# A change to a kernel

A Trainium2 kernel in raw Bass. Each change is traced through the code before it is run; then its result is given, and at the end why.

## The inputs

The reference program's inputs, by name, type and shape:

~~~text
L0_attn_x: float32 [1, 4096, 256]
L0_attn_W_kqv: float32 [256, 768]
L0_ffn_gate_weight: float32 [64, 256]
L0_ffn_e_bias: float32 [64]
L0_ffn_w1: float32 [64, 128, 256]
L0_ffn_w2: float32 [64, 256, 128]
L0_ffn_w3: float32 [64, 128, 256]
L0_ffn_shared_gate: float32 [256, 256]
L0_ffn_shared_up: float32 [256, 256]
L0_ffn_shared_down: float32 [256, 256]
L0_c: float32 [1, 256]
L0_wmod: float32 [256, 1536]
L1_attn_w_q: float32 [16, 16, 16]
L1_attn_w_k: float32 [16, 16, 16]
L1_attn_w_v: float32 [16, 16, 16]
L1_ffn_Wq: float32 [256, 512]
L1_ffn_Wk: float32 [256, 512]
L1_ffn_Wv: float32 [256, 512]
L1_ffn_Wqa: float32 [256, 64]
L1_ffn_Wqb: float32 [64, 512]
L1_ffn_Wka: float32 [256, 64]
L1_ffn_Wkb: float32 [64, 512]
L1_ffn_Wg1a: float32 [256, 16]
L1_ffn_Wg1b: float32 [16, 512]
L1_ffn_bg1: float32 [512]
L1_ffn_Wg2a: float32 [256, 16]
L1_ffn_Wg2b: float32 [16, 512]
L1_ffn_bg2: float32 [512]
L1_ffn_We: float32 [256, 4]
L1_ffn_Wga: float32 [256, 64]
L1_ffn_Wgb: float32 [64, 512]
L1_ffn_norm_w: float32 [64]
L1_ffn_Wo: float32 [512, 256]
L1_c: float32 [1, 256]
L1_wmod: float32 [256, 1536]
~~~

## The kernel

This version passes the check below. Parts that the changes do not touch are left out, as marked.

~~~python
from contextlib import ExitStack, contextmanager
import concourse.bass as bass
from concourse import mybir
P = 128
T = 4096
D = 256
KD = D // P
NT = T // P
CH = 512
NC = T // CH
TC = CH // P
LN_EPS = 1e-5
# ... lines 13 to 25 left out
TOPK = 8
NGRP, GE, TOPG = 8, 8, 4
ROUTE_SCALE = 2.5
SLOTS = E * CAP
PAY = D + E
TAKEN = -1e30
SPARE = P
# ... lines 33 to 36 left out
    def sem(name):
        taken.append(nc.alloc_semaphore(prefix + name))
        return taken[-1]
# ... lines 40 to 42 left out
def hold(eng, semaphore, value, passed):
    eng.wait_ge(semaphore, value)
    eng.sem_inc(passed, 1)
def modulation(nc, mod, ident, identb, c_in, w_in):
    with ExitStack() as ctx:
        sb = lambda n, s, d=F32: ctx.enter_context(nc.sbuf_tensor("mod_" + n, s, d))
        sem = ctx.enter_context(fresh_semaphores(nc, "mod_"))
# ... lines 50 to 59 left out
        ps = [[ctx.enter_context(nc.psum_tensor(f"ps_mod{l}{n}", [P, CH], F32)) for n in range(3)] for l in range(2)]
        c_loaded, w_loaded, c_exped, ones_set, id_clear, wide_ready, mod_summed, dve_step, ident_set = (
            sem(n) for n in ("c_loaded", "w_loaded", "c_exped", "ones_set", "id_clear", "wide_ready", "mod_summed",
                             "dve_step", "ident_set"))
# ... lines 64 to 126 left out
HG = 4
NG = H0 // HG
NPR = HG // 2
# ... lines 130 to 132 left out
BIAS = 2
AUX = BIAS + 2 * NPR
LAID = AUX + NPART * HD0
KROWS = AUX + 3 * HD0
def norm_chunk(dve, step, passed, base, x, stats, aggr, rstd, h, scale, shift, order=lambda ap: ap, out=None):
    for j in range(TC):
        last = dve.bn_stats(stats[:, j, :], x[:, j, :])
# ... lines 140 to 142 left out
        last = dve.bn_aggr(aggr[:, j, :], stats[:, j, :])
# ... lines 144 to 150 left out
        last = dve.tensor_scalar(h[:, j, :], x[:, j, :], aggr[:, j, 0:1], rstd[:, j:j + 1], ALU.subtract, ALU.mult)
# ... lines 152 to 173 left out
        sb = lambda n, s, d=F32: ctx.enter_context(nc.sbuf_tensor("proj_" + n, s, d))
        pb = lambda n, s, d=F32: ctx.enter_context(nc.psum_tensor("proj_" + n, s, d))
        sem = ctx.enter_context(fresh_semaphores(nc, "proj_"))
# ... lines 177 to 185 left out
        w_loaded, aux_set = sem("w_loaded"), sem("aux_set")
        x_loaded = [sem(f"x_loaded{i}") for i in range(2)]
        norm_step, hT_summed, hT_copied, dve_passed, sp_passed = (
            sem(n) for n in ("norm_step", "hT_summed", "hT_copied", "dve_passed", "sp_passed"))
# ... lines 190 to 322 left out
    def __init__(self, eng, semaphore, base=0, passed=None, always=False):
        self.eng, self.semaphore, self.base, self.n, self.passed, self.always = eng, semaphore, base, 0, passed, always
# ... lines 325 to 331 left out
    def __init__(self, keep):
        sb = lambda n, s, d=F32: keep("route_" + n, s, d)
        ngt = TC * NGRP
        self.pay, self.tok = sb("pay", [P, TC, PAY]), sb("tok", [P, TC * D])
        self.o = [sb(f"o{g}", [P, CH]) for g in range(NG)]
        self.wr, self.bias = sb("wr", [P, KD, E]), sb("e_bias_wide", [P, E])
        self.rden, self.stats = sb("rden", [P, TC, H0]), sb("stats", [P, TC, 6])
        self.aggr, self.rstd = sb("aggr", [P, TC, 2]), sb("rstd", [P, TC])
        self.scores, self.biased = sb("scores", [P, TC, E]), sb("biased", [P, TC, E])
        self.hi, self.lo = sb("hi", [P, ngt, 4]), sb("lo", [P, ngt, 4])
        self.hi2, self.lo2, self.mid2 = sb("hi2", [P, ngt, 2]), sb("lo2", [P, ngt, 2]), sb("mid2", [P, ngt, 2])
        self.hi3, self.lo3, self.mid3 = sb("hi3", [P, ngt, 1]), sb("lo3", [P, ngt, 1]), sb("mid3", [P, ngt, 1])
        self.gsum, self.rank = sb("gsum", [P, TC, NGRP]), sb("rank", [P, TC, NGRP])
        self.ahead, self.tied = sb("ahead", [P, TC, NGRP, NGRP]), sb("tied", [P, TC, NGRP, NGRP])
        self.open, self.picked = (a[:, :, :, :].rearrange("p n g e -> p n (g e)") for a in (self.tied, self.ahead))
        self.best, self.mask, self.maskb = sb("best", [P, TC, TOPK]), sb("mask", [P, TC, E]), sb("maskb", [P, TC, E], BF16)
        self.wsum, self.ranks = sb("wsum", [P, TC]), sb("ranks", [P, 2, TC, E])
        self.key8, self.none8 = sb("key8", [P, TC, TOPK]), sb("none8", [P, TC, TOPK])
        self.now = sb("now", [P, TC, TOPK], I32)
        self.taken, self.first_row, self.spare = sb("taken", [P, E]), sb("first_row", [P, E]), sb("spare", [P, 1])
        self.below = sb("below", [P, NGRP, NGRP])
        self.prior, self.onesb = sb("prior", [P, P], BF16), sb("onesb", [P, P], BF16)
        self.power, self.eps = sb("power", [P, TC]), sb("eps", [P, TC])
# ... lines 355 to 367 left out
        last = dve.bn_stats(r.stats[:, j, :], x(j))
    link(last, held=True)
    for j in range(TC):
        last = dve.bn_aggr(r.aggr[:, j, :], r.stats[:, j, :])
# ... lines 372 to 378 left out
        last = eng.tensor_scalar(r.pay[:, j, 0:D], x(j), r.aggr[:, j, 0:1], r.rstd[:, j:j + 1], ALU.subtract, ALU.mult)
# ... lines 380 to 415 left out
        last = dve.max(out=r.best[:, n, :], in_=r.open[:, n, :])
    link(last, held=True)
    for n in range(TC):
        last = dve.match_replace(out=r.picked[:, n, :], in_to_replace=r.best[:, n, :], in_values=r.open[:, n, :],
                                 imm_value=TAKEN)
# ... lines 421 to 445 left out
        last = dve.max(out=r.key8[:, n, :], in_=r.picked[:, n, :])
# ... lines 447 to 490 left out
    block, row = c + ahead // NG, ahead % NG
# ... lines 492 to 504 left out
        sb = lambda n, s, d=F32: ctx.enter_context(nc.sbuf_tensor("attn_" + n, s, d))
        pb = lambda n, s, d=F32: ctx.enter_context(nc.psum_tensor("attn_" + n, s, d))
        sem = ctx.enter_context(fresh_semaphores(nc, "attn_"))
# ... lines 508 to 511 left out
        zeros = sb("zeros", [P, PAY])
# ... lines 513 to 524 left out
        score_ready, exp_done, pv_done, o_copied, sp_passed, pool_passed, dve_passed = (
            sem(n) for n in ("score_ready", "exp_done", "pv_done", "o_copied", "sp_passed", "pool_passed", "dve_passed"))
        zeros_set, cleared, w_loaded, const_set = (sem(n) for n in ("zeros_set", "cleared", "w_loaded", "const_set"))
# ... lines 528 to 901 left out
    bias = slopes[:, None] * (np.arange(T, dtype=np.float32) - np.float32(T - 1))[None, :]
# ... lines 903 to 907 left out
        rest = bias[h].copy()
# ... lines 909 to 916 left out
        sb = lambda n, s, d=F32: ctx.enter_context(nc.sbuf_tensor("disp_" + n, s, d))
        pb = lambda n, s, d=F32: ctx.enter_context(nc.psum_tensor("disp_" + n, s, d))
        sem = ctx.enter_context(fresh_semaphores(nc, "disp_"))
# ... lines 920 to 925 left out
        part = [sb(f"part{m}", [P, 2, D]) for m in range(2)]
# ... lines 927 to 1086 left out
        sb = lambda n, s, d=F32: ctx.enter_context(nc.sbuf_tensor("exp_" + n, s, d))
        pb = lambda n, s, d=F32: ctx.enter_context(nc.psum_tensor("exp_" + n, s, d))
        sem = ctx.enter_context(fresh_semaphores(nc, "exp_"))
# ... lines 1090 to 1102 left out
        w13_loaded, w2_loaded, x_loaded, y_stored = (
            [sem(f"{n}{i}") for i in range(2)] for n in ("w13_loaded", "w2_loaded", "x_loaded", "y_stored"))
        (sp_passed, dve_passed, xT_summed, xT_copied, h_summed, gated, h_done, y_summed, y_copied, w_picked) = (
            sem(n) for n in ("sp_passed", "dve_passed", "xT_summed", "xT_copied", "h_summed", "gated", "h_done",
                             "y_summed", "y_copied", "w_picked"))
# ... lines 1108 to 1129 left out
                def load_x(e, i):
                    sp.dma_start(x[i][:, :, :], x_rows[bass.ds(e * CAP, CAP), :].rearrange("(c p) d -> p c d", p=P)
                                 ).then_inc(x_loaded[i], 16)
# ... lines 1133 to 1240 left out
SCALE1 = 1.0 / 16.0
# ... lines 1242 to 1248 stand in the diff
        sem = ctx.enter_context(fresh_semaphores(nc, "ra_"))
        kT, vals = sb("kT", [P, KD, T]), sb("vals", [P, NT, D])
# ... lines 1251 to 1253 left out
        rows, total = ([sb(f"{n}{i}", s) for i in range(2)] for n, s in (("rows", [P, TOPK, D]), ("total", [P, D])))
# ... lines 1255 to 1258 left out
        row = [sb(f"row{i}", [P, T]) for i in range(2)]
# ... lines 1260 to 1263 left out
        part, most, rinv = sb("part", [P, T // BLK]), sb("most", [P, 1]), sb("rinv", [P, 1])
        o_sb = sb("o_sb", [P, D])
        psS = [pb(f"psS{i}", [P, BLK]) for i in range(2)]
# ... lines 1267 to 1273 stand in the diff
                             "rot_step", "v_summed", "v_copied"))
        (mask_step, s_summed, s_copied, s_masked, top_ready, exped, t_turned, t_copied, o_summed, o_read, step) = (
# ... lines 1276 to 1278 left out
        blocks = lambda s: s // TC + 1
# ... lines 1280 to 1285 stand in the diff
                sp.dma_start(w[:, :, :, :], w_blocks).then_inc(w_loaded, 16)
                for c in range(NC):
                    if c:
# ... lines 1289 to 1294 stand in the diff
                pool.wait_ge(mask_step, 1)
# ... lines 1296 to 1577 left out
HL = 8
DK = 64
KDV = HL * DK
NE = 4
GC = P // 2
NPAIR = HL // 2
NS = 1 + NE
QSCALE = DK ** -0.5
GSCALE = 1.0 / 16.0
# ... lines 1587 to 1593 stand in the diff
        sem = ctx.enter_context(fresh_semaphores(nc, "low_"))
        w, we = sb("w", [P, KD, 2, P]), sb("we", [P, KD, NE])
# ... lines 1596 to 1601 stand in the diff
        free = sb("free", [P, NT])
        maskT = [sb(f"maskT{i}", [NE, CH]) for i in range(2)]
# ... lines 1604 to 1608 left out
        w_loaded = sem("w_loaded")
        hT_stored, low_stored, m2_stored, mask_stored = (
            [sem(f"{n}{i}") for i in range(2)] for n in ("hT_stored", "low_stored", "m2_stored", "mask_stored"))
        (norm_step, dve_passed, sp_passed, hT_summed, hT_copied, low_summed, low_copied, e_summed, e_copied, tri_step,
         centered, exped, step, turned, tcopied, same_summed, same_masked) = (
# ... lines 1614 to 1639 stand in the diff
                pool.memset(cen[:, :], 1.0).then_inc(tri_step, 1)
                pool.wait_ge(tri_step, 2)
                pool.affine_select(out=tri[:, :], in_=tri[:, :], compare_op=ALU.is_ge, fill=0.0, base=0,
                                   pattern=[[1, P]], channel_multiplier=-1).then_inc(tri_step, 1)
                pool.affine_select(out=cen[:, :], in_=cen[:, :], compare_op=ALU.is_ge, fill=0.0, base=GC - 1,
# ... lines 1645 to 1650 stand in the diff
                    act.wait_ge(hT_stored[i], 16 * t)
                    for k in range(KD):
                        act.wait_ge(hT_summed, KD * (c + 1) + k + 1)
# ... lines 1654 to 1667 stand in the diff
                    act.wait_ge(turned, c + 1)
                    if c >= 2:
                        act.wait_ge(mask_stored[c % 2], 16 * (c // 2))
                    act.activation(maskT[c % 2][:, :], psM[0:NE, :], ACT.Copy).then_inc(tcopied, 1)
            @block.vector
            def _(dve):
# ... lines 1674 to 1696 left out
                for c in range(NC):
# ... lines 1698 to 1700 left out
                    for x, what in enumerate((tri, cen)):
                        last = dve.tensor_tensor(m2[c % 2][:, :, x, :], psS[:, :, :],
# ... lines 1703 to 1705 left out
            def _(pe):
# ... lines 1707 to 1730 left out
                for c in range(NC):
# ... lines 1732 to 1739 left out
                    for j in range(TC):
# ... lines 1741 to 1758 stand in the diff
        ls = two("ls", [P, 3, KDV])
        eg, egn = sb("eg", [P, 2, KDV]), sb("egn", [P, 2, KDV])
        kx, q2s = sb("kx", [P, HL, DK]), sb("q2s", [P, KDV])
        kmx, ksum = sb("kmx", [P, HL]), sb("ksum", [P, HL])
# ... lines 1763 to 1775 stand in the diff
        oT = sb("oT", [P, NPAIR, P])
        ob = two("ob", [P, D])
# ... lines 1778 to 1780 left out
        NKV = NPAIR * NS * DK
# ... lines 1782 to 1789 stand in the diff
         ke_ready, qe_ready, feats_turned, feats_copied, scores_summed, scores_masked, dec_summed,
         dec_exped, kv_summed, kv_read, state_set, state_done, intra_inter, squared, ms_ready, eps_added, rms_ready, o_read,
# ... lines 1792 to 1798 left out
        Z1, Z2, ZG, K2, Q2, V, G1, G2, K1, Q1 = range(10)
        NP = 10
        def run(eng, prologue, iteration, epilogue):
# ... lines 1802 to 1810 left out
            epilogue((NT - 1, n // 2, 1))
# ... lines 1812 to 1830 stand in the diff
                    sp.dma_start(out[bass.ds(m * P, P), :], ob[i][:, :]).then_inc(stored[i], 16)
                def iteration(nxt, cur, prv):
                    if nxt is not None and not (isinstance(cur[0], int) and cur[0] == NT - 2):
                        hold(sp, scores_masked, 4 * (cur[0] + 1), sp_passed)
                        hold(sp, qe_ready, cur[0] + 1, sp_passed)
# ... lines 1836 to 1843 stand in the diff
            @block.gpsimd
            def _(pool):
# ... lines 1846 to 1854 left out
                pool.tensor_scalar(rwq[:, :], erw[:, :], QSCALE, None, ALU.mult).then_inc(const_set, 1)
                def expert_mask(m):
                    return emask[:, bass.ds(m, 1), :].rearrange("p a e -> p (a e)")
# ... lines 1858 to 1864 stand in the diff
                                                  emr[i][:, :, :], ALU.mult)
                    last.then_inc(qe_ready, 1)
                def half_masks(tile):
                    m, _, i = tile
                    pool.tensor_tensor(cme[i][:, :, :], expert_mask(m).unsqueeze(2).to_broadcast([P, NE, 2]),
                                       halves[:, :].unsqueeze(1).to_broadcast([P, NE, 2]), ALU.mult).then_inc(cme_ready, 1)
                def keys(tile):
                    m, _, i = tile
                    hold(pool, sparse_ready, 2 * m + 1, pool_passed)
                    for e in range(NE):
# ... lines 1875 to 1882 stand in the diff
                    hold(pool, ms_ready, m + 1, pool_passed)
                    pool.tensor_tensor(ms[:, :], ms[:, :], eps[:, :], ALU.add).then_inc(eps_added, 1)
                    hold(pool, eps_added, m + 1, pool_passed)
                    pool.tensor_tensor(ms[:, :], ms[:, :], power[:, :], ALU.pow).then_inc(rms_ready, 1)
# ... lines 1887 to 1896 stand in the diff
            def _(act):
                def copy_feats(tile):
                    m, _, i = tile
                    for x in range(4):
# ... lines 1901 to 1906 stand in the diff
                    act.wait_ge(gate_ready, m)
                    act.activation(zb[:, 2, :], psP[:, 0, :], ACT.Copy).then_inc(gate_copied, 1)
# ... lines 1909 to 1934 left out
                def exps(tile):
# ... lines 1936 to 1939 left out
                    act.activation(ls[i][:, 2, :], ls[i][:, 2, :], ACT.Exp).then_inc(sig_ready, 1)
                    act.wait_ge(projected, NP * m + G2 + 1)
                    act.activation(eg[:, :, :], psP[:, :, :], ACT.Exp, scale=GSCALE).then_inc(g_exped, 1)
                    act.activation(egn[:, :, :], psP[:, :, :], ACT.Exp, scale=-GSCALE).then_inc(g_exped, 1)
                def square(tile):
                    m, _, i = tile
# ... lines 1946 to 1951 stand in the diff
                    else:
# ... lines 1953 to 1976 stand in the diff
                    dve.wait_ge(squared, m + 1)
                    dve.tensor_reduce(ms[:, :], sq[:, :, :], AX, ALU.add).then_inc(ms_ready, 1)
                def add_bias(tile):
                    m, _, i = tile
                    for x, item in enumerate((Z1, Z2)):
                        dve.wait_ge(projected, NP * m + item + 1)
# ... lines 1983 to 1994 left out
                def center(tile):
# ... lines 1996 to 2000 left out
                    dve.tensor_tensor(kx[:, :, :], keys, kmx[:, :].unsqueeze(2).to_broadcast([P, HL, DK]),
                                      ALU.subtract).then_inc(k_centered, 1)
                def mask_scores(tile, kind):
                    m, _, i = tile
# ... lines 2005 to 2011 stand in the diff
                    m, _, i = tile
                    dve.wait_ge(lz_step, 3 * m + 3)
                    dve.scalar_tensor_tensor(out=ls[i][:, :, :], in0=zb[:, :, :], scalar=0.0, in1=lz[:, :, :],
                                             op0=ALU.min, op1=ALU.subtract).then_inc(ls_ready, 1)
                def output(tile):
                    m, h, i = tile
                    dve.wait_ge(y_summed, m + 1)
# ... lines 2019 to 2026 stand in the diff
                    dve.wait_ge(intra_inter, m)
# ... lines 2028 to 2034 stand in the diff
                def add_to_states(tile):
                    m, _, i = tile
                    dve.wait_ge(kv_summed, m + 1)
# ... lines 2038 to 2044 stand in the diff
                                      dec[:, :, :, 1].unsqueeze(3).to_broadcast([P, NPAIR, NS, DK]), ALU.mult
                                      ).then_inc(state_done, 1)
# ... lines 2047 to 2101 left out
                    output(tile)
# ... lines 2103 to 2115 stand in the diff
                        G1: (q2_scaled, m + 1), G2: (v_copied, m + 1), K1: (g_exped, 2 * m + 2),
# ... lines 2117 to 2134 stand in the diff
                    pe.wait_ge(dense_ready, 2 * m + 2)
# ... lines 2136 to 2248 left out
def program(nc, x, w_kqv, c0, wmod0, w_router, e_bias, w_gate, w_up, w_down, w13, w2t, c1, wmod1, w_rope, cos_t,
            sin_t, w_low, w_experts, w_qkv, w_lora_up, b_g1, b_g2, norm_w, w_o, k_aux, q_aux, out):
    dram = lambda name, shape, dt=F32: nc.dram_tensor(name, shape, dt).ap()
    with ExitStack() as whole:
        keep = lambda ctx, n, s, d=F32: ctx.enter_context(nc.sbuf_tensor(n, s, d))
        mod = [keep(whole, f"mod{l}", [P, 6, D]) for l in range(2)]
        ident, identb = keep(whole, "ident", [P, P]), keep(whole, "identb", [P, P], BF16)
        xres = keep(whole, "xres", [P, NT, D])
# ... lines 2257 to 2261 left out
        x_rows, y_rows = dram("x_rows", (SLOTS, PAY)), dram("y_rows", (SLOTS + SPARE, D))
        project_heads(nc, xres, mod[0], ident, x, w_kqv, q_laid, k_laid, v_aug, k_aux, q_aux)
        slots = keep(whole, "slots", [P, NT, TOPK], I32)
        with ExitStack() as ctx:
            r = Routing(lambda n, s, d: keep(ctx, n, s, d))
            bias_attention(nc, q_laid, k_laid, m_rows, v_aug, x_rows, y_rows, hT_rows, xres, mod[0], ident, r, slots,
# ... lines 2268 to 2295 stand in the diff
    import numpy as np
# ... lines 2297 to 2300 left out
    low, up, qkv = gla_weights(inputs)
    cos_t, sin_t = rope_tables()
    k_aux, q_aux = bias_constants()
    laid_out = dict(
        x=get("L0_attn_x"), w_kqv=get("L0_attn_W_kqv"), c0=by_column(get("L0_c")), wmod0=get("L0_wmod"),
        w_router=get("L0_ffn_gate_weight").T, e_bias=get("L0_ffn_e_bias"), w_gate=get("L0_ffn_shared_gate").T,
        w_up=get("L0_ffn_shared_up").T, w_down=get("L0_ffn_shared_down").T, w13=expert_weights(get("L0_ffn_w1"), get("L0_ffn_w3")),
        w2t=get("L0_ffn_w2").transpose(0, 2, 1),
        c1=by_column(get("L1_c")), wmod1=get("L1_wmod"),
        w_rope=rope_weights(get("L1_attn_w_q"), get("L1_attn_w_k"), get("L1_attn_w_v")), cos_t=cos_t, sin_t=sin_t,
        w_low=low, w_experts=get("L1_ffn_We"), w_qkv=qkv, w_lora_up=up, b_g1=get("L1_ffn_bg1"),
        b_g2=get("L1_ffn_bg2"), norm_w=get("L1_ffn_norm_w"), w_o=get("L1_ffn_Wo"), k_aux=k_aux, q_aux=q_aux)
# ... lines 2313 to 2321 left out
~~~

## The check

Each version is built for the chip and then run in the instruction-level simulator with its race detector on. The run must end, and the outputs must be finite and agree with the reference within bounds. A version can fail by a data race, a semaphore race, a deadlock, NaN or inf, wrong values, a read of memory that it has not written, or a refusal by the build. The simulator fills memory that was never written with NaN and refuses most reads of bytes that still belong to an earlier tile.

## Change 1, to the kernel above

~~~diff
--- before.py
+++ after.py
@@ -1242,7 +1242,7 @@
 MASKED = -1e38
 BLK = CH
 AHEAD1 = TC + 2
-def rope_attention(nc, xres, slots, y_rows, mod_before, mod, ident, w_blocks, cos_t, sin_t):
+def rope_attention(nc, xres, slots, y_rows, mod_before, mod, ident, w_blocks, cos_t, sin_t, x_mid):
     with ExitStack() as ctx:
         sb = lambda n, s, d=F32: ctx.enter_context(nc.sbuf_tensor("ra_" + n, s, d))
         pb = lambda n, s, d=F32: ctx.enter_context(nc.psum_tensor("ra_" + n, s, d))
@@ -1267,7 +1267,7 @@
         psT = [pb(f"psT{i}", [P, BLK]) for i in range(2)]
         psO = [pb(f"psO{i}", [P, D]) for i in range(2)]
         psR = [pb(f"psR{i}", [P, CH]) for i in range(2)]
-        w_loaded, t_loaded = sem("w_loaded"), sem("t_loaded")
+        w_loaded, t_loaded, x_stored = sem("w_loaded"), sem("t_loaded"), sem("x_stored")
         gathered = [sem(f"gathered{i}") for i in range(2)]
         (rows_read, sum_step, norm_step, hT_summed, hT_copied, ab_summed, ab_read, rot_step, v_summed, v_copied) = (
             sem(n) for n in ("rows_read", "sum_step", "norm_step", "hT_summed", "hT_copied", "ab_summed", "ab_read",
@@ -1280,6 +1280,11 @@
         before = lambda s: sum(blocks(n) for n in range(s))
         plain = lambda s: before(s) - s
         following = lambda s: s // TC + 1 if s // TC + 1 < NC else None
+        added = lambda s: 2 * min(s + 2, NT) + 3 * (s + 1)
+        def store_rows(sp, c):
+            sp.wait_ge(step, added(c * TC + TC - 1))
+            tiles = slice(c * TC, (c + 1) * TC)
+            sp.dma_start(x_mid[:, tiles, :], xres[:, tiles, :]).then_inc(x_stored, 16)
         with nc.Block() as block:
             @block.sync
             def _(sp):
@@ -1289,6 +1294,11 @@
                         sp.wait_ge(ab_read, NAB * c)
                     for buf, src in ((cos, cos_t), (sin, sin_t)):
                         sp.dma_start(buf[:, :, :], src[:, :, c * CH:(c + 1) * CH]).then_inc(t_loaded, 16)
+                    if c >= 3:
+                        store_rows(sp, c - 3)
+                for c in range(NC - 3, NC):
+                    store_rows(sp, c)
+                sp.wait_ge(x_stored, 16 * NC)
             @block.gpsimd
             def _(pool):
                 pool.memset(mask[:, :], 0.0).then_inc(mask_step, 1)
@@ -1587,7 +1597,17 @@
 EPS1 = 1e-5
 LORA, GLR = 64, 16
 LOW_Q, LOW_K, LOW_GATE, LOW_G1, LOW_G2 = (0, 0), (0, 64), (1, 0), (1, 64), (1, 96)
-def low_rank(nc, xres, mod, ident, hT_d, low_d, m2_d, emT_d, emask, erw, tri, cen, w_low, w_e):
+UP_Z, UP_GATE, UP_K, UP_Q, UP_GK, UP_Q_LOW = range(6)
+UPS = 6
+LOW_STORES = 12 * 16
+class GlaWeights:
+    def __init__(self, keep):
+        self.qkv = [keep("gw_qkv" + n, [P, 3, KD, KDV], F32R) for n in ("_high", "_low")]
+        self.up = keep("gw_up", [P, UPS, KDV], F32R)
+        self.cen = keep("gw_cen", [P, P], F32R)
+        self.wo, self.bias, self.nw = keep("gw_wo", [P, NPAIR, D], F32), keep("gw_bias", [P, 2, KDV], F32), keep("gw_nw", [P, 1], F32)
+def low_rank(nc, xres, mod, ident, hT_d, lz_d, lg_d, m2_d, emT_d, emask, erw, tri, cen, w_low, w_e, gw, w_qkv, w_up, biases,
+             norm_w, w_o):
     with ExitStack() as ctx:
         sb = lambda n, s, d=F32: ctx.enter_context(nc.sbuf_tensor("low_" + n, s, d))
         pb = lambda n, s, d=F32: ctx.enter_context(nc.psum_tensor("low_" + n, s, d))
@@ -1596,6 +1616,8 @@
         h = [sb(f"h{i}", [P, TC, D]) for i in range(2)]
         hT = [sb(f"hT{i}", [P, KD, CH]) for i in range(2)]
         low = [sb(f"low{i}", [P, 2, CH]) for i in range(2)]
+        lowh, lowl = ([sb(f"{n}{i}", [P, 2, CH], F32R) for i in range(2)] for n in ("lowh", "lowl"))
+        qkv, up = sb("qkv", [P, 3, KD, KDV]), sb("up", [P, UPS, KDV])
         stats, aggr, rstd = sb("stats", [P, TC, 6]), sb("aggr", [P, TC, 2]), sb("rstd", [P, TC])
         logits = sb("logits", [P, NT, NE])
         probs, most, total = sb("probs", [P, NT, NE]), sb("most", [P, NT]), sb("total", [P, NT])
@@ -1614,26 +1636,46 @@
             sem(n) for n in ("norm_step", "dve_passed", "sp_passed", "hT_summed", "hT_copied", "low_summed",
                              "low_copied", "e_summed", "e_copied", "tri_step", "centered", "exped", "step", "turned",
                              "tcopied", "same_summed", "same_masked"))
+        g_loaded, low_high, low_parts, pool_passed, w_high, w_parts = (
+            sem(n) for n in ("g_loaded", "low_high", "low_parts", "pool_passed", "w_high", "w_parts"))
         with nc.Block() as block:
             @block.sync
             def _(sp):
                 sp.dma_start(w[:, :, :, :], w_low).then_inc(w_loaded, 16)
                 sp.dma_start(we[:, :, :], w_e.rearrange("(k p) n -> p k n", p=P)).then_inc(w_loaded, 16)
+                for dst, src in ((qkv[:, :, :, :], w_qkv), (up[:, :, :], w_up),
+                                 (gw.wo[:, :, :], w_o.rearrange("(a p) d -> p a d", p=P)),
+                                 (gw.bias[:, 0, :], biases[0].partition_broadcast(P)),
+                                 (gw.bias[:, 1, :], biases[1].partition_broadcast(P)),
+                                 *((gw.nw[rows, :], norm_w.rearrange("(d o) -> d o", o=1))
+                                   for rows in (slice(0, DK), slice(DK, P)))):
+                    sp.dma_start(dst, src).then_inc(g_loaded, 16)
                 with sp.Fori(0, NC // 2) as t:
                     for i in range(2):
                         c = 2 * t + i
                         hold(sp, hT_copied, KD * (c + 1), sp_passed)
                         sp.dma_start(hT_d[:, :, bass.ds(c * CH, CH)], hT[i][:, :, :]).then_inc(hT_stored[i], 16)
-                        hold(sp, low_copied, 2 * (c + 1), sp_passed)
-                        sp.dma_start(low_d[:, :, bass.ds(c * CH, CH)], low[i][:, :, :]).then_inc(low_stored[i], 16)
+                        hold(sp, low_parts, c + 1, sp_passed)
+                        n = bass.ds(c * CH, CH)
+                        high, rest = lowh[i], lowl[i]
+                        for g, r in ((0, LOW_G1[1]), (1, LOW_G2[1])):
+                            for x, part in enumerate((high, rest, high)):
+                                sp.dma_start(lz_d[g, x * GLR:(x + 1) * GLR, n],
+                                             part[r:r + GLR, 1, :].bitcast(F32)).then_inc(low_stored[i], 16)
+                        for x, ((b, r), (first, second)) in enumerate(((LOW_GATE, (high, rest)), (LOW_K, (rest, high)),
+                                                                       (LOW_Q, (high, rest)))):
+                            for y, part in enumerate((first, second)):
+                                sp.dma_start(lg_d[y * LORA:(y + 1) * LORA, x, n],
+                                             part[r:r + LORA, b, :].bitcast(F32)).then_inc(low_stored[i], 16)
                 for c in range(NC):
                     sp.wait_ge(tcopied, c + 1)
                     sp.dma_start(emT_d[:, c * CH:(c + 1) * CH], maskT[c % 2][:, :]).then_inc(mask_stored[c % 2], 16)
                     sp.wait_ge(same_masked, c + 1)
                     sp.dma_start(m2_d[:, c * TC:(c + 1) * TC, :, :], m2[c % 2][:, :, :, :]).then_inc(m2_stored[c % 2], 16)
                 for i in range(2):
-                    for done in (hT_stored, low_stored, m2_stored, mask_stored):
+                    for done in (hT_stored, m2_stored, mask_stored):
                         sp.wait_ge(done[i], 16 * NC // 2)
+                    sp.wait_ge(low_stored[i], LOW_STORES * NC // 2)
             @block.gpsimd
             def _(pool):
                 pool.memset(tri[:, :], 1.0).then_inc(tri_step, 1)
@@ -1645,6 +1687,21 @@
                                    pattern=[[0, P]], channel_multiplier=-1).then_inc(tri_step, 1)
                 pool.wait_ge(tri_step, 4)
                 pool.tensor_tensor(cen[:, :], tri[:, :], cen[:, :], ALU.subtract).then_inc(tri_step, 1)
+                with pool.Fori(0, NC // 2) as t:
+                    for i in range(2):
+                        c = 2 * t + i
+                        hold(pool, low_high, c + 1, pool_passed)
+                        hold(pool, low_stored[i], LOW_STORES * t, pool_passed)
+                        pool.tensor_tensor(lowl[i][:, :, :], low[i][:, :, :], lowh[i][:, :, :].bitcast(F32),
+                                           ALU.subtract).then_inc(low_parts, 1)
+                hold(pool, w_high, 3, pool_passed)
+                pool.tensor_tensor(gw.qkv[1][:, :, :, :], qkv[:, :, :, :], gw.qkv[0][:, :, :, :].bitcast(F32),
+                                   ALU.subtract).then_inc(w_parts, 1)
+                for n, (rows, blocks) in enumerate(((slice(0, P), slice(UP_GK, UPS)), (slice(2 * GLR, 3 * GLR), slice(UP_Z, UP_Z + 1)),
+                                                    (slice(DK + 2 * GLR, DK + 3 * GLR), slice(UP_Z, UP_Z + 1)))):
+                    hold(pool, w_parts, n + 1, pool_passed)
+                    pool.tensor_tensor(gw.up[rows, blocks, :], up[rows, blocks, :], gw.up[rows, blocks, :].bitcast(F32),
+                                       ALU.subtract).then_inc(w_parts, 1)
             @block.scalar
             def _(act):
                 def copies(c, t, i, another):
@@ -1654,14 +1711,21 @@
                         act.activation(hT[i][:, k, :], psT[k][:, :], ACT.Copy).then_inc(hT_copied, 1)
                     if another:
                         sqrt_chunk(act, norm_step, NORM_STEPS * (c + 1), rstd)
-                    act.wait_ge(low_stored[i], 16 * t)
+                    act.wait_ge(low_stored[i], LOW_STORES * t)
                     for m in range(2):
                         act.wait_ge(low_summed, 2 * c + m + 1)
                         act.activation(low[i][:, m, :], psL[m][:, :], ACT.Copy).then_inc(low_copied, 1)
+                    act.wait_ge(low_copied, 2 * (c + 1))
+                    act.activation(lowh[i][:, :, :], low[i][:, :, :], ACT.Copy).then_inc(low_high, 1)
                     act.wait_ge(e_summed, c + 1)
                     act.activation(logits[:, bass.ds(c * TC, TC), :], psE[:, :, :], ACT.Copy).then_inc(e_copied, 1)
                 sqrt_chunk(act, norm_step, 0, rstd)
                 chunk_pairs(copies)(act)
+                act.wait_ge(g_loaded, 112)
+                act.wait_ge(tri_step, 5)
+                act.activation(gw.qkv[0][:, :, :, :], qkv[:, :, :, :], ACT.Copy).then_inc(w_high, 1)
+                act.activation(gw.up[:, :, :], up[:, :, :], ACT.Copy).then_inc(w_high, 1)
+                act.activation(gw.cen[:, :], cen[:, :], ACT.Copy).then_inc(w_high, 1)
                 act.wait_ge(centered, 1)
                 act.activation(probs[:, :, :], probs[:, :, :], ACT.Exp).then_inc(exped, 1)
                 for c in range(NC):
@@ -1741,18 +1805,19 @@
                         cols = maskT[c % 2][:, j * P:(j + 1) * P]
                         mm = pe.matmul(psS[:, j, :], cols, cols, start=True, stop=True)
                     mm.then_inc(same_summed, 1)
-def linear_attention(nc, xres, mod, ident, hT_d, low_d, m2_d, emT_d, emask, erw, tri, cen, w_qkv, w_up, biases, norm_w, w_o, out):
+def linear_attention(nc, space, mod, ident, x_mid, hT_d, lz_d, lg_d, m2_d, emT_d, emask, erw, tri, gw, out):
     with ExitStack() as ctx:
         sb = lambda n, s, d=F32: ctx.enter_context(nc.sbuf_tensor("gla_" + n, s, d))
         pb = lambda n, s, d=F32: ctx.enter_context(nc.psum_tensor("gla_" + n, s, d))
         sem = ctx.enter_context(fresh_semaphores(nc, "gla_"))
         two = lambda n, s: [sb(f"{n}{i}", s) for i in range(2)]
-        wqkv = sb("wqkv", [P, 3, KD, KDV])
-        wup = sb("wup", [P, 2, KDV])
-        wo = sb("wo", [P, NPAIR, D])
-        bias = sb("bias", [P, 2, KDV])
-        nw = sb("nw", [P, 1])
-        hc, lc, m2c = two("hc", [P, KD, P]), two("lc", [P, 2, P]), two("m2c", [P, 2, P])
+        two_r = lambda n, s: [sb(f"{n}{i}", s, F32R) for i in range(2)]
+        wqkv, wup, cen, wo, bias, nw = gw.qkv, gw.up, gw.cen, gw.wo, gw.bias, gw.nw
+        hc, m2s = two("hc", [P, KD, P]), two("m2s", [P, P])
+        lcz, lcg, m2g = two_r("lcz", [P, P]), two_r("lcg", [P, 3, P]), two_r("m2g", [P, P])
+        hch, hcl = sb("hch", [P, KD, P], F32R), sb("hcl", [P, KD, P], F32R)
+        lsh, lsl = sb("lsh", [P, 2, KDV], F32R), sb("lsl", [P, 2, KDV], F32R)
+        xr = two("xr", [P, D])
         halves = sb("halves", [P, 2])
         zb = sb("zb", [P, 3, KDV])
         lz = sb("lz", [P, 3, KDV])
@@ -1763,13 +1828,17 @@
         rwq = sb("rwq", [P, NT])
         v, kg1, gs = two("v", [P, KDV]), two("kg1", [P, KDV]), two("gs", [P, KDV])
         qg1, kg2, qg2 = sb("qg1", [P, KDV]), sb("kg2", [P, KDV]), sb("qg2", [P, KDV])
-        ke = two("ke", [P, NE, KDV])
+        flat = space[:, :, :].rearrange("p n d -> p (n d)")
+        ke = [flat[:, i * NE * KDV:(i + 1) * NE * KDV].rearrange("p (e d) -> p e d", e=NE) for i in range(2)]
         emr = two("emr", [P, NE, P])
         cme = two("cme", [P, NE, 2])
         ftT = sb("ftT", [P, 4, NPAIR, P])
         qeT = sb("qeT", [P, NPAIR, NE, P])
         a1, a2 = sb("a1", [P, HL, P]), sb("a2", [P, HL, P])
-        s_end, s_mid = sb("s_end", [P, NPAIR, NS, DK]), sb("s_mid", [P, NPAIR, NS, 2, DK])
+        n_mid, n_end = NPAIR * NS * 2 * DK, NPAIR * NS * DK
+        states = flat[:, 2 * NE * KDV:2 * NE * KDV + n_mid + n_end]
+        s_mid = states[:, 0:n_mid].rearrange("p (a e x d) -> p a e x d", a=NPAIR, e=NS, x=2)
+        s_end = states[:, n_mid:n_mid + n_end].rearrange("p (a e d) -> p a e d", a=NPAIR, e=NS)
         dec = sb("dec", [P, NPAIR, NS, 2])
         sq, on = sb("sq", [P, HL, DK]), sb("on", [P, HL, DK])
         ms, power, eps = (sb(n, [P, HL]) for n in ("ms", "power", "eps"))
@@ -1782,8 +1851,10 @@
         kv = psS[:, 0:NKV].rearrange("p (a e d) -> p a e d", a=NPAIR, e=NS)
         pdec = psS[:, NKV:NKV + NPAIR * NS * 2].rearrange("p (a e c) -> p a e c", a=NPAIR, e=NS)
         psO = pb("psO", [P, HL, DK])
-        w_loaded = sem("w_loaded")
         loaded = [sem(f"loaded{i}") for i in range(2)]
+        x_loaded = [sem(f"x_loaded{i}") for i in range(2)]
+        h_high, h_low, ls_high, ls_low = (sem(n) for n in ("h_high", "h_low", "ls_high", "ls_low"))
+        LD = 7 * 16
         stored = [sem(f"stored{i}") for i in range(2)]
         (sp_passed, pool_passed, const_set, halves_step, projected, biased, gate_copied, lz_step, ls_ready, k_centered,
          k_exped, k_step, q2_scaled, v_copied, g_exped, sig_ready, dense_ready, sparse_ready, gate_ready, cme_ready,
@@ -1812,19 +1883,19 @@
         with nc.Block() as block:
             @block.sync
             def _(sp):
-                for dst, src in ((wqkv[:, :, :, :], w_qkv), (wup[:, :, :], w_up),
-                                 (wo[:, :, :], w_o.rearrange("(a p) d -> p a d", p=P)),
-                                 (bias[:, 0, :], biases[0].partition_broadcast(P)),
-                                 (bias[:, 1, :], biases[1].partition_broadcast(P)),
-                                 *((nw[rows, :], norm_w.rearrange("(d o) -> d o", o=1))
-                                   for rows in (slice(0, DK), slice(DK, P)))):
-                    sp.dma_start(dst, src).then_inc(w_loaded, 16)
                 def load(tile):
                     m, _, i = tile
                     sp.dma_start(hc[i][:, :, :], hT_d[:, :, bass.ds(m * P, P)]).then_inc(loaded[i], 16)
-                    sp.dma_start(lc[i][:, :, :], low_d[:, :, bass.ds(m * P, P)]).then_inc(loaded[i], 16)
-                    sp.dma_start(m2c[i][:, :, :], m2_d[:, bass.ds(m, 1), :, :].rearrange("p a x t -> p (a x) t")).then_inc(loaded[i], 16)
+                    for g in range(2):
+                        sp.dma_start(lcz[i][g * DK:g * DK + 3 * GLR, :].bitcast(F32),
+                                     lz_d[g, :, bass.ds(m * P, P)]).then_inc(loaded[i], 16)
+                    sp.dma_start(lcg[i][:, :, :].bitcast(F32), lg_d[:, :, bass.ds(m * P, P)]).then_inc(loaded[i], 16)
+                    for x, dst in enumerate((m2s[i][:, :], m2g[i][:, :].bitcast(F32))):
+                        sp.dma_start(dst, m2_d[:, bass.ds(m, 1), x, :].rearrange("p a t -> p (a t)")).then_inc(loaded[i], 16)
                     sp.dma_start(emr[i][:, :, :], emT_d[:, bass.ds(m * P, P)].partition_broadcast(P)).then_inc(loaded[i], 16)
+                def load_x(tile):
+                    m, _, i = tile
+                    sp.dma_start(xr[i][:, :], x_mid[:, bass.ds(m, 1), :].rearrange("p a d -> p (a d)")).then_inc(x_loaded[i], 16)
                 def store(tile):
                     m, _, i = tile
                     hold(sp, y_ready, m + 1, sp_passed)
@@ -1836,8 +1907,12 @@
                         load((cur[0] + 2, cur[1] + 1, cur[2]))
                     if prv is not None:
                         store(prv)
+                        if nxt is not None:
+                            load_x(nxt)
                 load((0, 0, 0))
                 load((1, 0, 1))
+                load_x((0, 0, 0))
+                load_x((1, 0, 1))
                 run(sp, lambda tile: None, iteration, store)
                 for i in range(2):
                     sp.wait_ge(stored[i], 16 * NT // 2)
@@ -1858,7 +1933,7 @@
                 def queries(tile):
                     m, h, i = tile
                     hold(pool, feats_copied, 4 * m + 4, pool_passed)
-                    hold(pool, loaded[i], 64 * (h + 1), pool_passed)
+                    hold(pool, loaded[i], LD * (h + 1), pool_passed)
                     hold(pool, intra_inter, m, pool_passed)
                     for b in range(NPAIR):
                         last = pool.tensor_tensor(qeT[:, b, :, :], ftT[:, 3, b, :].unsqueeze(1).to_broadcast([P, NE, P]),
@@ -1875,8 +1950,21 @@
                         last = pool.tensor_tensor(ke[i][:, e, :], kg2[:, :],
                                                   emask[:, bass.ds(m, 1), e].to_broadcast([P, KDV]), ALU.mult)
                     last.then_inc(ke_ready, 1)
+                def split_h(tile):
+                    m, _, i = tile
+                    hold(pool, h_high, m + 1, pool_passed)
+                    pool.tensor_tensor(hcl[:, :, :], hc[i][:, :, :], hch[:, :, :].bitcast(F32),
+                                       ALU.subtract).then_inc(h_low, 1)
+                def split_ls(tile):
+                    m, _, i = tile
+                    for x in range(2):
+                        hold(pool, ls_high, 2 * m + x + 1, pool_passed)
+                        pool.tensor_tensor(lsl[:, x, :], ls[i][:, x, :], lsh[:, x, :].bitcast(F32),
+                                           ALU.subtract).then_inc(ls_low, 1)
                 def prologue(tile):
+                    split_h(tile)
                     half_masks(tile)
+                    split_ls(tile)
                     keys(tile)
                 def root(tile):
                     m, _, i = tile
@@ -1887,10 +1975,12 @@
                 def iteration(nxt, cur, prv):
                     if prv is not None:
                         root(prv)
+                    if nxt is not None:
+                        split_h(nxt)
                     queries(cur)
                     if nxt is not None:
                         half_masks(nxt)
-                    if nxt is not None:
+                        split_ls(nxt)
                         keys(nxt)
                 run(pool, prologue, iteration, root)
             @block.scalar
@@ -1901,6 +1991,16 @@
                         act.wait_ge(feats_turned, 4 * m + x + 1)
                         act.activation(ftT[:, x, :, :].rearrange("p a t -> p (a t)"), psW[x % 2][:, :], ACT.Copy
                                        ).then_inc(feats_copied, 1)
+                def split_h(tile):
+                    m, h, i = tile
+                    act.wait_ge(loaded[i], LD * (h + 1))
+                    act.wait_ge(projected, NP * m)
+                    act.activation(hch[:, :, :], hc[i][:, :, :], ACT.Copy).then_inc(h_high, 1)
+                def split_ls(tile):
+                    m, _, i = tile
+                    act.wait_ge(ls_ready, m + 1)
+                    for x in range(2):
+                        act.activation(lsh[:, x, :], ls[i][:, x, :], ACT.Copy).then_inc(ls_high, 1)
                 def log_sigmoids(tile, cur):
                     m, _, i = tile
                     act.wait_ge(projected, NP * m + ZG + 1)
@@ -1946,6 +2046,8 @@
                     act.wait_ge(intra_inter, m + 1)
                     act.activation(sq[:, :, :], psO[:, :, :], ACT.Square, scale=DK ** -0.5).then_inc(squared, 1)
                 def iteration(nxt, cur, prv):
+                    if nxt is not None:
+                        split_h(nxt)
                     copy_feats(cur)
                     if nxt is not None:
                         log_sigmoids(nxt, cur)
@@ -1953,24 +2055,24 @@
                         decays(cur)
                     if nxt is not None:
                         q2_and_v(nxt)
+                        split_ls(nxt)
                     if prv is not None:
                         copy_o(prv)
                     if nxt is not None:
                         exps(nxt)
                     square(cur)
                 def prologue(tile):
+                    split_h(tile)
                     log_sigmoids(tile, None)
                     q2_and_v(tile)
+                    split_ls(tile)
                     exps(tile)
                 def epilogue(tile):
                     copy_o(tile)
                 run(act, prologue, iteration, epilogue)
             @block.vector
             def _(dve):
-                for state in (s_end, s_mid):
-                    last = dve.memset(state[:], 0.0)
-                last.then_inc(state_done, 1)
-                dve.wait_ge(w_loaded, 112)
+                dve.memset(states, 0.0).then_inc(state_done, 1)
                 dve.tensor_scalar(wo[:, :, :], wo[:, :, :], nw[:, 0:1], None, ALU.mult).then_inc(wo_set, 1)
                 def mean_square(tile):
                     m, _, i = tile
@@ -2005,7 +2107,7 @@
                     for x in (2 * kind, 2 * kind + 1):
                         dve.wait_ge(scores_summed, 4 * m + x + 1)
                         dst = (a1, a2)[x // 2][:, x % 2::2, :]
-                        what = (tri[:, :], m2c[i][:, 0, :])[x // 2]
+                        what = (tri[:, :], m2s[i][:, :])[x // 2]
                         dve.tensor_tensor(dst, psW[(x + 1) % 2][:, :].rearrange("p (h t) -> p h t", h=4),
                                           what.unsqueeze(1).to_broadcast([P, 4, P]), ALU.mult).then_inc(scores_masked, 1)
                 def log_sigmoid(tile):
@@ -2019,8 +2121,8 @@
                     dve.wait_ge(stored[i], 16 * h)
                     dve.tensor_tensor(ob[i][:, :], psW[0][:, 0:D], mod[:, GB, :], ALU.mult).then_inc(y_read, 1)
                     dve.wait_ge(y_read, m + 1)
-                    dve.tensor_tensor(ob[i][:, :], ob[i][:, :], xres[:, bass.ds(m, 1), :].rearrange("p a d -> p (a d)"),
-                                      ALU.add).then_inc(y_ready, 1)
+                    dve.wait_ge(x_loaded[i], 16 * (h + 1))
+                    dve.tensor_tensor(ob[i][:, :], ob[i][:, :], xr[i][:, :], ALU.add).then_inc(y_ready, 1)
                 def decay_states(tile):
                     m, _, i = tile
                     dve.wait_ge(dec_exped, m + 1)
@@ -2028,7 +2130,7 @@
                     dve.wait_ge(state_done, m + 1)
                     for x in range(2):
                         part = slice(x * DK, (x + 1) * DK)
-                        last = dve.tensor_tensor(s_mid[part, :, :, x, :], s_end[part],
+                        last = dve.tensor_tensor(s_mid[part, :, :, x, :], s_end[part, :, :, :],
                                                  dec[part, :, :, 0].unsqueeze(3).to_broadcast([DK, NPAIR, NS, DK]),
                                                  ALU.mult)
                     last.then_inc(state_set, 1)
@@ -2038,7 +2140,7 @@
                     dve.wait_ge(state_set, m + 1)
                     for x in range(2):
                         part = slice(x * DK, (x + 1) * DK)
-                        last = dve.tensor_tensor(s_end[part], kv[part], s_mid[part, :, :, x, :], ALU.add)
+                        last = dve.tensor_tensor(s_end[part, :, :, :], kv[part, :, :, :], s_mid[part, :, :, x, :], ALU.add)
                     last.then_inc(kv_read, 1)
                     dve.wait_ge(kv_read, m + 1)
                     dve.tensor_tensor(s_end[:, :, :, :], s_end[:, :, :, :],
@@ -2103,13 +2205,12 @@
                 run(dve, prologue, iteration, epilogue)
             @block.tensor
             def _(pe):
-                pe.wait_ge(w_loaded, 112)
                 pe.wait_ge(wo_set, 1)
                 def project(tile, item):
                     m, h, i = tile
                     ps = psP[:, item % 2, :]
                     if item == Z1:
-                        pe.wait_ge(loaded[i], 64 * (h + 1))
+                        pe.wait_ge(loaded[i], LD * (h + 1))
                     semaphore, value = {
                         Z1: (dense_ready, 2 * m), Z2: (dense_ready, 2 * m), ZG: (biased, 2 * m + 1),
                         K2: (biased, 2 * m + 2), Q2: (gate_copied, m + 1), V: (k_centered, m + 1),
@@ -2117,18 +2218,27 @@
                         Q1: (g_exped, 2 * m + 2)}[item]
                     pe.wait_ge(semaphore, value)
                     if item in (G1, G2):
-                        if item == G1:
-                            pe.wait_ge(ls_ready, m + 1)
                         x = item - G1
-                        mm = pe.matmul(ps, (cen[:, :], m2c[i][:, 1, :])[x], ls[i][:, x, :], start=True, stop=True)
+                        pe.wait_ge(ls_low, 2 * m + x + 1)
+                        for part in (lsh, lsl):
+                            mm = pe.matmul(ps, (cen[:, :], m2g[i][:, :])[x], part[:, x, :], start=(part is lsh),
+                                           stop=(part is lsl))
                     elif item in (Q1, K1, V):
                         x = {Q1: 0, K1: 1, V: 2}[item]
+                        if item == V:
+                            pe.wait_ge(h_low, m + 1)
                         for k in range(KD):
-                            mm = pe.matmul(ps, hc[i][:, k, :], wqkv[:, x, k, :], start=(k == 0), stop=(k == KD - 1))
+                            for h_part, w_part in ((hch, wqkv[0]), (hch, wqkv[1]), (hcl, wqkv[0])):
+                                mm = pe.matmul(ps, h_part[:, k, :], w_part[:, x, k, :], start=(k == 0 and w_part is wqkv[0]
+                                               and h_part is hch), stop=(k == KD - 1 and h_part is hcl))
+                    elif item in (Z1, Z2):
+                        rows = slice((item - Z1) * DK, (item - Z1) * DK + 3 * GLR)
+                        mm = pe.matmul(ps, lcz[i][rows, :], wup[rows, UP_Z, :], start=True, stop=True)
                     else:
-                        (b, r), rows = {Z1: (LOW_G1, GLR), Z2: (LOW_G2, GLR), ZG: (LOW_GATE, LORA), K2: (LOW_K, LORA),
-                                        Q2: (LOW_Q, LORA)}[item]
-                        mm = pe.matmul(ps, lc[i][r:r + rows, b, :], wup[r:r + rows, b, :], start=True, stop=True)
+                        x, block, rest, rows = {ZG: (0, UP_GATE, UP_GK, slice(0, LORA)), K2: (1, UP_K, UP_GK, slice(LORA, P)),
+                                                Q2: (2, UP_Q, UP_Q_LOW, slice(0, LORA))}[item]
+                        pe.matmul(ps, lcg[i][:, x, :], wup[:, block, :], start=True, stop=False)
+                        mm = pe.matmul(ps, lcg[i][rows, x, :], wup[rows, rest, :], start=False, stop=True)
                     mm.then_inc(projected, 1)
                 def turn_feats(tile):
                     m, _, i = tile
@@ -2268,28 +2378,34 @@
                            w_router, e_bias)
             shared_expert(nc, xres, mod[0], ident, hT_rows, x_rows, r, slots, w_gate, w_up, w_down)
         experts(nc, ident, x_rows, y_rows, w13, w2t)
-        rope_attention(nc, xres, slots, y_rows, mod[0], mod[1], ident, w_rope, cos_t, sin_t)
-        hT_d, low_d = dram("hT_d", (P, KD, T)), dram("low_d", (P, 2, T))
+        x_mid = dram("x_mid", (P, NT, D))
+        rope_attention(nc, xres, slots, y_rows, mod[0], mod[1], ident, w_rope, cos_t, sin_t, x_mid)
+        hT_d, lz_d, lg_d = dram("hT_d", (P, KD, T)), dram("lz_d", (2, 3 * GLR, T)), dram("lg_d", (P, 3, T))
         m2_d, emT_d = dram("m2_d", (P, NT, 2, P)), dram("emT_d", (NE, T))
         with ExitStack() as ctx:
             emask, erw = keep(ctx, "emask", [P, NT, NE]), keep(ctx, "erw", [P, NT])
             tri, cen = keep(ctx, "tri", [P, P]), keep(ctx, "cen", [P, P])
-            low_rank(nc, xres, mod[1], ident, hT_d, low_d, m2_d, emT_d, emask, erw, tri, cen, w_low, w_experts)
-            linear_attention(nc, xres, mod[1], ident, hT_d, low_d, m2_d, emT_d, emask, erw, tri, cen, w_qkv, w_lora_up,
-                             [b_g1, b_g2], norm_w, w_o, out[0])
+            gw = GlaWeights(lambda n, s, d: keep(ctx, n, s, d))
+            low_rank(nc, xres, mod[1], ident, hT_d, lz_d, lg_d, m2_d, emT_d, emask, erw, tri, cen, w_low, w_experts, gw,
+                     w_qkv, w_lora_up, [b_g1, b_g2], norm_w, w_o)
+            linear_attention(nc, xres, mod[1], ident, x_mid, hT_d, lz_d, lg_d, m2_d, emT_d, emask, erw, tri, gw, out[0])
 def expert_weights(w1, w3):
     import numpy as np
     by_row = np.stack([w.reshape(E, F, KD, P).transpose(0, 3, 2, 1) for w in (w1, w3)], axis=2)
     return by_row.reshape(E, P, 2 * KD * F)
 def gla_weights(inputs):
     import numpy as np
-    low, up = np.zeros((P, KD, 2, P), np.float32), np.zeros((P, 2, KDV), np.float32)
+    low, up = np.zeros((P, KD, 2, P), np.float32), np.zeros((P, UPS, KDV), np.float32)
+    places = {"Wg1b": [(UP_Z, x * GLR) for x in range(3)], "Wg2b": [(UP_Z, DK + x * GLR) for x in range(3)],
+              "Wgb": [(UP_GATE, 0), (UP_GATE, LORA), (UP_GK, 0)], "Wkb": [(UP_K, 0), (UP_K, LORA), (UP_GK, LORA)],
+              "Wqb": [(UP_Q, 0), (UP_Q, LORA), (UP_Q_LOW, 0)]}
     for (b, r), down_name, up_name in ((LOW_Q, "Wqa", "Wqb"), (LOW_K, "Wka", "Wkb"), (LOW_GATE, "Wga", "Wgb"),
                                        (LOW_G1, "Wg1a", "Wg1b"), (LOW_G2, "Wg2a", "Wg2b")):
         a, u = np.asarray(inputs["L1_ffn_" + down_name]), np.asarray(inputs["L1_ffn_" + up_name])
         n = a.shape[1]
         low[:, :, b, r:r + n] = a.reshape(KD, P, n).transpose(1, 0, 2)
-        up[r:r + n, b, :] = u
+        for block, row in places[up_name]:
+            up[row:row + n, block, :] = u
     qkv = np.stack([np.asarray(inputs["L1_ffn_" + n]).reshape(KD, P, KDV) for n in ("Wq", "Wk", "Wv")])
     return low, up, qkv.transpose(2, 0, 1, 3)
 def kernel(**inputs):
~~~

### Trace

1. The hunks in order:
 - `rope_attention` gains `x_mid`, `x_stored`, `added` and `store_rows`.
 - `low_rank` gains the `gw` weights, `lowh`/`lowl`, staging `qkv`/`up`, six semaphores, twelve small stores per chunk, pool subtractions and act copies.
 - `linear_attention` takes `space` (xres) for `ke`, `s_mid` and `s_end`. It adds `lcz`, `lcg`, `m2s`, `m2g`, `hch`, `hcl`, `lsh`, `lsl` and `xr`, sets `LD = 7 * 16`, adds splits on act and pool, and makes the projections F32R.
 - `program` and `gla_weights` change the DRAM shapes and the layout of `up`.

2. `store_rows` waits for `added(4c+3)`. For c=0 that is 2·5+3·4=22; for c=7 it is 2·32+3·32=160. The formula fits two early steps per tile, one tile ahead, and three late steps. The `step` increments are left out, so only the pattern can be judged. Can it block the table loads? The load of chunk c follows `store_rows(c-4)`, and by `following` chunk c is projected while chunk c-1 is attended, so tiles of chunk c-4 are already complete. The final wait is 16·8=128 for eight stores. No cycle shows here.

3. `low_rank` loading: seven DMAs increment `g_loaded` (qkv, up, wo, two biases, two nw), and act waits for 112. `tri_step` goes memset 1, memset 2, selects 3 and 4, subtract 5, so `act.wait_ge(tri_step, 5)` is met before `gw.cen` is copied. `w_high` reaches 3. `w_parts` reaches 1 after qkv, and the holds for 1, 2, 3 are met in turn. Every element of `gw.up` and `gw.qkv[1]` is written.

4. Chunk stores: 2·3 + 3·2 = 12 DMAs, 192 per buffer visit. At t=0 the waits are for 0; at t=1 for 192; at t=3 for 576; at the end 768 = `LOW_STORES * NC // 2`. Can a later batch fill an earlier count? Batch t is issued after `low_parts` c+1, which comes after pool's hold on 192·t, so batches never overlap. Act overwrites `low[i]` and `lowh[i]` after the same wait. Pool's reads of both precede `low_parts`, hence those stores. Closed.

5. Layout. `lz_d` rows hold high, rest, high. `up` block UP_Z holds three copies at 0, 16, 32, with rows 32:48 (and 96:112) replaced by the low part. The sum is high·W, rest·W, high·Wlow. Gate: (high, rest) against UP_GATE, then rows 0:64 (high) against UP_GK rows 0:64. K is stored (rest, high), so its high half is rows 64:128, matching UP_GK rows 64:128, where `places` puts Wkb. Q uses UP_Q_LOW rows 0:64. All match. In `lcz`, rows 48:64 and 112:128 are never written, but the matmuls take only 0:48 and 64:112. No unwritten read.

6. DMAs between F32R and DRAM: the Trainium skill (DMA page) says a float32r destination always casts, and casts belong to GpSimd's queue. Each sync DMA bitcasts the tile to F32 on its SBUF side, so both dtypes agree. The values going into `lcz` and `lcg` were written as F32R before. `m2g` comes from the same-expert mask product times `cen`, small integers provided the left-out mask is 0/1. Both operands of each new projection matmul are F32R. Pool's new operands are all SBUF.

7. Space in `linear_attention`, in bytes per partition:
 - Whole-program tensors: mods 12288, idents 768, xres 32768, slots 1024: 46848.
 - emask, erw, tri, cen: 1664.
 - `gw`: 24576+12288+512+4096+4096+4 = 45572. Running 94084.
 - hc to xr: 2048+1024+1024+3072+1024+2048+8192+2048 = 20480, giving 114564.
 - halves, zb, lz, ls: 24584; eg, egn: 8192; kx, q2s, kmx, ksum, rwq: 4288; giving 151628.
 - v, kg1, gs: 12288; three q/k tiles: 6144; emr, cme: 4160; ftT, qeT: 16384; a1, a2: 8192; giving 198796.
 - dec 160, sq and on 4096, ms/power/eps 96, oT 2048, ob 2048: 207244.
 The limit is about 208 KiB, so about 5,600 remain. The old total was 203660, so growth is 3584. Lines left out could hold a little more. `low_rank` is at most about 176 KiB. It fits as printed.

8. Alias in xres: `ke` takes 2·4·512=4096 elements, `s_mid` 4·5·2·64=2560, `s_end` 1280; the sum 7936 is within 8192. No overlap. The final residual now reads `xr`, loaded from `x_mid`, whose stores were awaited. `dve.memset(states, 0.0)` covers both states once, and `state_done` becomes 1 as before.

9. Loads: hc 1, lcz 2, lcg 1, m2 2, emr 1 = 7, matching `LD`. `load(cur+2)` follows `scores_masked` and `qe_ready` of cur. Those come after every projection of cur, and among these V waits for `h_low`, which comes after act's and pool's reads of `hc[i]`. For `xr`: the prologue loads tiles 0 and 1; iteration cur=1 stores 0, then loads 2; cur=30 loads 31. `y_ready` of the previous tile covers the read of that buffer.

10. Single `hch`: act waits `projected` NP·m, so K1 and Q1 of tile m-1 are finished. Pool's `hcl` follows `h_high`. Does act's wait close a cycle? The next act step, `copy_feats(cur)`, needs `feats_turned`, and `turn_feats` waits `dense_ready` 2m+2, which already follows Q1. Nothing new is demanded.

11. `lsh`/`lsl`: act writes after `q2_and_v(nxt)`, which comes after V, so G1 and G2 of the previous tile are done. `ls[i]` is rewritten by DVE for m+2 only after act's `lz` work, which follows a wait on all projections through tile m+1, hence pool's read. Closed.

12. Cycles through pool: V(nxt) needs `h_low`, which follows `root(prv)`, needing `ms_ready`. `square(prv)` ends act's preceding iteration. DVE's place for `mean_square(prv)` is left out; trouble needs it behind something that needs V(nxt). G1 needs `ls_low`, after `queries(cur)`, whose `feats_copied` act finishes before `log_sigmoids(nxt)`. Act's `split_ls(nxt)` now precedes `copy_o(prv)`, so `log_sigmoid(nxt)` on DVE must not sit behind `output(prv)`. That order is left out too. The printed lines show no cycle.

13. PSUM groups: `start` is true only for k=0, `hch`, `wqkv[0]`; `stop` for k=1, `hcl`. G1 and G2 start with `lsh` and stop with `lsl`. The gate, K and Q pairs are start, then stop, in one bank. Z1 and Z2 use different banks. The PSUM page requires the first matmul alone to clear the bits, which holds. The Trainium skill warns about different row tiles of one tiling mode in one bank; here one full-height matmul precedes a half-height one, and matmuls complete in order.

14. Weighing: counts, layouts, aliases and space agree. The riskiest new access is the reuse of xres for `ke` and the states, closed by `sp.wait_ge(x_stored, 16 * NC)` and the `xr` loads. The remaining doubt is a cycle through the unprinted DVE order, then the tight space. The forecast is a pass.

Verdict before the run: it passes the check (chance of passing: 77 in 100).

### Result

The version passed the check. It also gave the right result on a Trainium2 chip.

## Why change 1 passed

A near version failed with a data race:

~~~text
RaceCondition: Serialization hazard (Pool instruction with Q7 core 2 reading SBUF partitions 32-47 then Pool instruction with Q7 core 0 reading SBUF partitions 32-47): the earlier instruction is Pool instruction #806 and engine Pool is only synchronized with Pool instructions through #802 when the current instruction issues; two Q7 cores both reading, or both writing, the same 16 SBUF partitions at the same time can corrupt data and hang the Pool engine (seen on trn2 hardware). Make the Pool engine wait for the earlier instruction's completion before it issues the current one.
Earlier instruction:
[cut]
~~~

From that version to this one:

~~~diff
--- before.py
+++ after.py
@@ -1698,6 +1698,7 @@
                 pool.tensor_tensor(gw.qkv[1][:, :, :, :], qkv[:, :, :, :], gw.qkv[0][:, :, :, :].bitcast(F32),
                                    ALU.subtract).then_inc(w_parts, 1)
-                for rows, blocks in ((slice(0, P), slice(UP_GK, UPS)), (slice(2 * GLR, 3 * GLR), slice(UP_Z, UP_Z + 1)),
-                                     (slice(DK + 2 * GLR, DK + 3 * GLR), slice(UP_Z, UP_Z + 1))):
+                for n, (rows, blocks) in enumerate(((slice(0, P), slice(UP_GK, UPS)), (slice(2 * GLR, 3 * GLR), slice(UP_Z, UP_Z + 1)),
+                                                    (slice(DK + 2 * GLR, DK + 3 * GLR), slice(UP_Z, UP_Z + 1)))):
+                    hold(pool, w_parts, n + 1, pool_passed)
                     pool.tensor_tensor(gw.up[rows, blocks, :], up[rows, blocks, :], gw.up[rows, blocks, :].bitcast(F32),
                                        ALU.subtract).then_inc(w_parts, 1)
~~~

The easiest place to break is Pool's three subtractions into `gw.up`. The first takes rows `slice(0, P)`, so core 2 reads partitions 32 to 47. The second takes `slice(2 * GLR, 3 * GLR)`, start 32, so core 0 reads the same partitions. The third starts at 96, which core 6 of the first covers.

The rule comes from the message: two Q7 cores both reading, or both writing, the same 16 partitions at once can corrupt data and hang Pool, so Pool must wait for the earlier instruction's completion. The GPSIMD page adds that consecutive Pool instructions are no barrier between cores. Different free-dimension blocks, `UP_GK` against `UP_Z`, do not help.

`hold(pool, w_parts, n + 1, pool_passed)` closes it. `w_parts` is 1 after the `gw.qkv[1]` subtraction and 2 after the first `gw.up` one. The trip n=1 waits for 2, so the full-height subtraction has finished; n=2 waits for 3.

The near version lacks only that line. Its message, core 2 then core 0 on partitions 32-47, likely names the first and second `gw.up` subtractions; the later text is cut.

The trace in hindsight. Step 3 came closest to the deciding place: it recounted "the holds for 1, 2, 3 are met in turn", but as a liveness and coverage check. It never asked what the holds prevent, and step 14 ranked the reuse of `xres` as the riskiest access. The Q7 core overlap was therefore not closed by any step.

The space total recounts to 207244 bytes, about 5,600 below the limit of about 208 KiB. Steps 2 and 12 rested on left-out `step` increments and DVE order; the pass settles that the build fits and that no deadlock arose. The "about 176 KiB" for `low_rank` was given without a sum.

To carry over. When Pool instructions with different start partitions follow each other, map each operand's 16-partition groups to Q7 cores from its own start, and require a completion wait wherever two different cores meet the same group, even if the columns are disjoint.
